# A change to a kernel

A Trainium2 kernel in Tile for eight cores. Each change is traced through the code before it is run; then its result is given, and at the end why.

## The inputs

From the reference program:

~~~python
kernel_name = 'mk_decoder_preln_d1_seqx_r4_c11409'
~~~

The reference program's inputs, by name, type and shape, before any split over the cores:

~~~text
x: bfloat16 [8, 256, 256]
ctx_768: bfloat16 [8, 256, 192]
L0_attn_W_qkvb: bfloat16 [256, 3088]
L0_attn_W_o: bfloat16 [1024, 256]
L0_attn_ln_g: bfloat16 [256]
L0_attn_ln_b: bfloat16 [256]
L0_xattn_Wq: bfloat16 [256, 1024]
L0_xattn_Wk: bfloat16 [192, 1024]
L0_xattn_Wv: bfloat16 [192, 1024]
L0_xattn_Wout: bfloat16 [1024, 256]
L0_xattn_bout: bfloat16 [256]
L0_ffn_router_w: bfloat16 [256, 8]
L0_ffn_w1: bfloat16 [8, 256, 1024]
L0_ffn_w2: bfloat16 [8, 1024, 256]
~~~

## The kernel

This version passes the check below.

~~~python
import numpy as np
from concourse import mybir
import concourse.bass as bass
BF = mybir.dt.bfloat16
F32 = mybir.dt.float32
U32 = mybir.dt.uint32
AF = mybir.ActivationFunctionType
OP = mybir.AluOpType
AX = mybir.AxisListType
MESH = ("core_a", "core_b", "hbm")
GROUPS = [list(range(8))]
def input_shard_spec():
    return {
        "L0_xattn_Wq": (None, MESH),
        "L0_xattn_Wk": (None, MESH),
        "L0_xattn_Wv": (None, MESH),
        "L0_ffn_w1": (MESH, None, None),
        "L0_ffn_w2": (MESH, None, None),
    }
def _consts():
    import ml_dtypes
    p = np.arange(128)
    t, b = p // 16, p % 16
    same_b = b[:, None] == b[None, :]
    strict = same_b & (t[:, None] < t[None, :])
    incl = same_b & (t[:, None] <= t[None, :])
    same_t = t[:, None] == t[None, :]
    l1 = same_t & (b[:, None] < b[None, :])
    u = t[:, None] < t[None, :]
    blk = np.zeros((128, 2))
    blk[:64, 0] = 1
    blk[64:, 1] = 1
    iota = np.broadcast_to(np.arange(1, 257), (128, 256))
    cb = np.concatenate([np.eye(128), -1.0 * strict, incl, blk, l1, u, same_t, np.ones((128, 128)), iota], axis=1)
    cf = np.concatenate([
        np.eye(128), np.ones((128, 128)),
        np.broadcast_to(np.arange(8), (128, 8)),
        1 + p[:, None] + 128 * np.arange(16)[None, :],
        np.broadcast_to(256.0 * np.arange(8) + 1, (128, 8)),
    ], axis=1)
    spread = np.zeros((8, 4, 2, 64))
    for h in range(8):
        spread[h, h // 2, h % 2] = 1
    own = np.zeros((8, 128, 256), np.float32)
    for c in range(8):
        m = np.zeros((2, 8, 8))
        m[:, :, c] = 1
        own[c, :, :128] = m.reshape(1, 128)
        m = np.zeros((2, 8, 8))
        m[:, c, :] = 1
        own[c, :, 128:] = m.reshape(1, 128)
    return (cb.astype(ml_dtypes.bfloat16), cf.astype(np.float32), own, spread.reshape(8, 512).astype(ml_dtypes.bfloat16))
def kernel(tc, ins, outs):
    nc = tc.nc
    out = outs[0]
    EPS = 1e-5
    GAP_LN = 9
    LAG = 2
    SM = 1.5 / float(np.sqrt(128.0))
    KN2 = (60.0 / (16.0 * SM)) ** 2
    cb_np, cf_np, own_np, cs_np = _consts()
    cb_d = nc.inline_tensor(cb_np)
    cf_d = nc.inline_tensor(cf_np)
    own_d = nc.inline_tensor(own_np)
    cs_d = nc.inline_tensor(cs_np)
    pid_a = nc.sync.partition_id()
    import contextlib
    import itertools
    with contextlib.ExitStack() as es:
        P = lambda name, bufs=1: es.enter_context(tc.sbuf_pool(name=name, bufs=bufs))
        wp = P("weights")
        st = P("state")
        tmp = P("tmp", 2)
        tmp3 = P("tmp3", 4)
        tmp1 = P("tmp1", 1)
        psS = es.enter_context(tc.psum_pool(name="psS", bufs=3))
        psO = es.enter_context(tc.psum_pool(name="psO", bufs=3))
        psM = es.enter_context(tc.psum_pool(name="psM", bufs=2))
        cur = {"p": "s"}
        def M(name, dt=F32, n=512, tag=None):
            tag = tag or cur["p"]
            pool = {"s": psS, "o": psO, "m": psM}[tag]
            return pool.tile([128, n], dt, name=name, tag=tag)
        zero = wp.tile([128, 512], BF, name="zero")
        nc.vector.memset(zero[:], 0.0)
        ones1 = wp.tile([1, 512], BF, name="ones1")
        nc.vector.memset(ones1[:], 1.0)
        neg1 = wp.tile([128, 1], F32, name="neg1")
        nc.vector.memset(neg1[:], -1.0)
        xt = [st.tile([128, 256], BF, name=f"xt{g}") for g in range(2)]
        def load_x(g):
            src = ins["x"][:, 128 * g:128 * g + 128, :].rearrange("t (b r) d -> t b r d", r=8)
            nc.sync.dma_start(out=xt[g][:], in_=src[:, :, bass.ds(pid_a, 1), :].rearrange("t b o d -> t (b o) d"))
        load_x(0)
        idt = wp.tile([128, 128], BF, name="idt")
        nc.scalar.dma_start(out=idt[:], in_=cb_d[:, 0:128])
        wqkv = [wp.tile([128, 2, 1544], BF, name=f"wqkv{hf}") for hf in range(2)]
        wsrc = ins["L0_attn_W_qkvb"].rearrange("(k p) n -> p k n", p=128)
        cm = wp.tile([128, 258], BF, name="cm")
        ctx = wp.tile([128, 16, 192], BF, name="ctx")
        csrc = ins["ctx_768"].rearrange("b s c -> (b s) c").rearrange("(p j) c -> p j c", j=16)
        for hf in range(2):
            for k in range(2):
                nc.sync.dma_start(out=wqkv[hf][:, k, :], in_=wsrc[:, k, 1544 * hf:1544 * hf + 1544])
            if hf == 0:
                nc.sync.dma_start(out=cm[:], in_=cb_d[:, 128:386])
        nc.sync.dma_start(out=ctx[:], in_=csrc)
        load_x(1)
        cb = wp.tile([128, 768], BF, name="cb")
        nc.sync.dma_start(out=cb[:], in_=cb_d[:, 386:1154])
        cf = wp.tile([128, 288], F32, name="cf")
        nc.sync.dma_start(out=cf[:], in_=cf_d[:, :])
        spread = wp.tile([8, 512], BF, name="spread")
        nc.sync.dma_start(out=spread[:], in_=cs_d[:, :])
        vecs = wp.tile([128, 3, 256], BF, name="vecs")
        for i, nme in enumerate(("L0_attn_ln_g", "L0_attn_ln_b", "L0_xattn_bout")):
            nc.sync.dma_start(out=vecs[:, i], in_=ins[nme].rearrange("(o n) -> o n", o=1).to_broadcast([128, 256]))
        wkv = wp.tile([96, 2, 2, 128], BF, name="wkv")
        for i, nme in enumerate(("L0_xattn_Wk", "L0_xattn_Wv")):
            nc.sync.dma_start(out=wkv[:, :, i], in_=ins[nme].rearrange("(k p) n -> p k n", p=96))
        wo = wp.tile([128, 8, 256], BF, name="wo")
        nc.sync.dma_start(out=wo[:], in_=ins["L0_attn_W_o"].rearrange("(k p) n -> p k n", p=128))
        wq = wp.tile([128, 2, 128], BF, name="wq")
        nc.sync.dma_start(out=wq[:], in_=ins["L0_xattn_Wq"].rearrange("(k p) n -> p k n", p=128))
        wout = wp.tile([128, 8, 256], BF, name="wout")
        nc.sync.dma_start(out=wout[:], in_=ins["L0_xattn_Wout"].rearrange("(k p) n -> p k n", p=128))
        rw = wp.tile([128, 2, 8], BF, name="rw")
        nc.sync.dma_start(out=rw[:], in_=ins["L0_ffn_router_w"].rearrange("(k p) n -> p k n", p=128))
        w1 = wp.tile([128, 2, 1024], BF, name="w1")
        nc.sync.dma_start(out=w1[:], in_=ins["L0_ffn_w1"][0].rearrange("(k p) n -> p k n", p=128))
        w2 = wp.tile([128, 8, 256], BF, name="w2")
        nc.sync.dma_start(out=w2[:], in_=ins["L0_ffn_w2"][0].rearrange("(k p) n -> p k n", p=128))
        own = wp.tile([128, 256], F32, name="own")
        nc.sync.dma_start(out=own[:], in_=own_d[bass.ds(pid_a, 1)].rearrange("o p n -> (o p) n"))
        rwc = wp.tile([128, 2, 8], F32, name="rwc")
        ident = idt[:]
        maskT = cm[:, 0:256]
        blk2 = cm[:, 256:258]
        L1m, Um, STm = cb[:, 0:128], cb[:, 128:256], cb[:, 256:384]
        ones_b = cb[:, 384:512]
        iota = cb[:, 512:768]
        identf = cf[:, 0:128]
        ones_f = cf[:, 128:256]
        iota8 = cf[:, 256:264]
        slotid = cf[:, 264:280]
        mh = wp.tile([128, 1], F32, name="mh")
        nc.gpsimd.memset(mh[:], -0.5)
        mhalf = mh[:]
        def center_router():
            pc = M("prw", tag="o")
            for k in range(2):
                nc.tensor.matmul(pc[:, 0:8], lhsT=ones_b, rhs=rw[:, k, :], start=(k == 0), stop=(k == 1))
            mn = wp.tile([128, 8], F32, name="rwmean")
            nc.vector.tensor_scalar(mn[:], pc[:, 0:8], 1.0 / 256, None, OP.mult)
            nc.vector.tensor_tensor(rwc[:], rw[:], mn[:].unsqueeze(1).to_broadcast([128, 2, 8]), OP.subtract)
        def rstd_of(src, nm):
            s6 = tmp.tile([128, 6], F32, name=f"s6{nm}", tag=f"s6{nm[-1]}")
            nc.vector.bn_stats(s6[:], src)
            mv = tmp.tile([128, 2], F32, name=f"mv{nm}", tag=f"mv{nm[-1]}")
            nc.vector.bn_aggr(mv[:], s6[:])
            ve = tmp.tile([128, 1], F32, name=f"ve{nm}", tag=f"ve{nm[-1]}")
            nc.vector.tensor_scalar(ve[:], mv[:, 1:2], EPS, None, OP.add)
            rs = tmp.tile([128, 1], F32, name=f"rs{nm}", tag=f"rs{nm[-1]}")
            nc.gpsimd.tensor_tensor(rs[:], ve[:], mhalf, OP.pow)
            return mv[:, 0:1], rs[:]
        h32 = [st.tile([128, 256], F32, name=f"h32{g}") for g in range(2)]
        hT = [st.tile([128, 2, 128], BF, name=f"hT{g}") for g in range(2)]
        phi = [[st.tile([128, 8, 128], BF, name=f"phi{g}{hf}") for hf in range(2)] for g in range(2)]
        Y = [[st.tile([128, 512], BF, name=f"Y{g}{hf}") for hf in range(2)] for g in range(2)]
        AT = [st.tile([128, 16, 256], BF, name=f"AT{g}", tag=f"AT{g}") for g in range(2)]
        gam = [[st.tile([128, 8], F32, name=f"gam{g}{hf}") for hf in range(2)] for g in range(2)]
        rmB = [[st.tile([128, 512], BF, name=f"rmB{g}{hf}") for hf in range(2)] for g in range(2)]
        x1 = [st.tile([128, 256], F32, name=f"x1{g}") for g in range(2)]
        x1nT = [st.tile([128, 2, 128], BF, name=f"x1nT{g}") for g in range(2)]
        xall = [st.tile([128, 8, 2, 128], BF, name=f"xall{g}") for g in range(2)]
        w4 = [wqkv[hf][:].rearrange("p k (h c) -> p k h c", c=193) for hf in range(2)]
        wqk = [wp.tile([128, 2, 2, 512], BF, name=f"wqk{hf}") for hf in range(2)]
        def run(gen):
            for _ in gen:
                pass
        def wqk_copy(hf, k, kq, eng):
            off = 64 - 64 * kq
            eng(wqk[hf][:, k, kq, :].rearrange("p (h c) -> p h c", c=64), w4[hf][:, k, :, off:off + 64])
        def transpose_to(dst, src_bf, nm):
            pt = M(f"pt{nm}", BF, 1024)
            for k in range(2):
                nc.tensor.transpose(pt[:, 128 * k:128 * k + 128], src_bf[:, 128 * k:128 * k + 128], ident)
            return nc.vector.tensor_copy(dst[:].rearrange("p k n -> p (k n)"), pt[:, :256])
        def fw_ln(g):
            s6 = tmp.tile([128, 6], F32, name=f"s6a{g}", tag=f"s6{g}")
            nc.vector.bn_stats(s6[:], xt[g][:])
            yield
            mv = tmp.tile([128, 2], F32, name=f"mva{g}", tag=f"mv{g}")
            nc.vector.bn_aggr(mv[:], s6[:])
            yield
            ve = tmp.tile([128, 1], F32, name=f"vea{g}", tag=f"ve{g}")
            nc.vector.tensor_scalar(ve[:], mv[:, 1:2], EPS, None, OP.add)
            rs = tmp.tile([128, 1], F32, name=f"rsa{g}", tag=f"rs{g}")
            nc.gpsimd.tensor_tensor(rs[:], ve[:], mhalf, OP.pow)
            yield
            hb = tmp1.tile([128, 256], BF, name=f"hb{g}", tag=f"hb{g}")
            nc.vector.tensor_scalar(hb[:], xt[g][:], mv[:, 0:1], rs[:], OP.subtract, OP.mult)
            nc.gpsimd.tensor_scalar(h32[g][:], xt[g][:], mv[:, 0:1], rs[:], OP.subtract, OP.mult)
            yield
            transpose_to(hT[g], hb, f"h{g}")
        def fw_front(g, hf, kqs=(0, 1)):
            for kq in kqs:
                pk = M(f"pk{g}{hf}{kq}")
                nc.tensor.matmul(pk[:], lhsT=ones1[:, 0:128], rhs=ones1[:], start=True, stop=True, skip_group_check=True)
                if g == 0:
                    yield
                for jj in range(4):
                    for k in range(2):
                        nc.tensor.matmul(pk[:, 128 * jj:128 * jj + 128], lhsT=wqk[hf][:, k, kq, 128 * jj:128 * jj + 128], rhs=hT[g][:, k, :], start=False, stop=True, skip_group_check=True)
                e1 = tmp.tile([128, 512], F32, name=f"e1{g}{hf}{kq}", tag=f"e1{g}")
                nc.scalar.activation(e1[:], pk[:], AF.Exp, bias=neg1[:])
                yield
                if True:
                    nc.vector.scalar_tensor_tensor(phi[g][hf][:, 4 * kq:4 * kq + 4, :].rearrange("p b n -> p (b n)"), e1[:], 1.0, pk[:], OP.min, OP.max)
                yield
        def fw_beta(g, hf):
            sb = M(f"sb{g}{hf}")
            for k in range(2):
                nc.tensor.matmul(sb[:, 0:8], lhsT=hT[g][:, k, :], rhs=w4[hf][:, k, :, 192], start=(k == 0), stop=(k == 1))
            be = tmp.tile([128, 8], F32, name=f"be{g}{hf}", tag=f"be{g}")
            nc.scalar.activation(be[:], sb[:, 0:8], AF.Tanh, scale=0.5)
            yield
            sm = M(f"sm{g}{hf}")
            for j in range(8):
                nc.tensor.matmul(sm[:, 2 * j:2 + 2 * j], lhsT=phi[g][hf][:, j, :], rhs=blk2, start=True, stop=True)
            nk = tmp.tile([128, 16], F32, name=f"nk{g}{hf}", tag=f"nk{g}")
            nc.vector.tensor_copy(nk[:], sm[:, 0:16])
            rr = rrs[g, hf] = tmp.tile([128, 16], F32, name=f"rr{g}{hf}", tag=f"rr{g}")
            nc.vector.reciprocal(rr[:], nk[:])
            if g == 0 and hf == 1:
                yield
            nc.vector.scalar_tensor_tensor(be[:], be[:], 1.0, rr[:, 0:8], OP.add, OP.mult)
            nc.vector.scalar_tensor_tensor(gam[g][hf][:], be[:], 0.5, rr[:, 0:8], OP.mult, OP.mult)
            nks[g, hf] = nk
        def fw_v(g, hf):
            pv = M(f"pv{g}{hf}")
            for k in range(2):
                nc.tensor.matmul(pv[:], lhsT=hT[g][:, k, :], rhs=w4[hf][:, k, :, 128:192], start=(k == 0), stop=(k == 1))
            yield
            nc.vector.tensor_tensor(Y[g][hf][:].rearrange("p (h d) -> p h d", d=64), pv[:].rearrange("p (h d) -> p h d", d=64),
                                    nks[g, hf][:, 0:8].unsqueeze(2).to_broadcast([128, 8, 64]), OP.mult)
        nks = {}
        apool = {}
        rrs = {}
        def fw_gram(g, hf):
            for jj in range(2):
                yield
                pg = [M(f"pg{g}{hf}{jj}{r}", tag=("m" if g else None)) for r in range(2)]
                for q in range(2):
                    j = 2 * jj + q
                    for r in range(2):
                        ph = phi[g][hf][64 * r:64 * r + 64]
                        nc.tensor.matmul(pg[r][:, 256 * q:256 * q + 256].rearrange("p (a n) -> p a n", a=2), lhsT=ph[:, j, :],
                                         rhs=ph.rearrange("p (a j) n -> p a j n", a=2)[:, :, j, :], start=True, stop=True)
                for r in range(2):
                    for q in range(2):
                        hh = 2 * (2 * jj + q) + r
                        h = 8 * hf + hh
                        if r == 1 and hf + jj + q < 3:
                            raw = tmp.tile([128, 256], BF, name=f"raw{g}{h}", tag=f"raw{g}")
                            nc.scalar.activation(raw[:], pg[r][:, 256 * q:256 * q + 256], AF.Copy, scale=gam[g][hf][:, hh:hh + 1])
                            apool[g] = nc.gpsimd.tensor_tensor(AT[g][:, h, :], raw[:], maskT, OP.mult)
                        else:
                            nc.vector.scalar_tensor_tensor(AT[g][:, h, :], pg[r][:, 256 * q:256 * q + 256], gam[g][hf][:, hh:hh + 1], maskT, OP.mult, OP.mult)
        def fw_scale(g, hf, rr):
            run(fw_scale2(g, hf, rr))
        def fw_scale2(g, hf, rr):
            pr = M(f"pr{g}{hf}")
            nc.tensor.transpose(pr[:8, 0:128], rr[:, 8:16], identf)
            rT = tmp1.tile([8, 128], BF, name=f"rT{g}{hf}", tag=f"rT{g}{hf}")
            nc.vector.tensor_scalar(rT[:], pr[:8, 0:128], 0.125, None, OP.mult)
            yield
            yield
            pb = M(f"pb{g}{hf}")
            for j in range(4):
                nc.tensor.matmul(pb[:, 128 * j:128 * j + 128], lhsT=spread[:, 128 * j:128 * j + 128], rhs=rT[:], start=True, stop=True)
            nc.scalar.copy(rmB[g][hf][:], pb[:])
        def fw_iter(g, f, it, nch):
            w = 1024 // nch
            fn = [tmp.tile([128, w], BF, name=f"f{g}{it}{c}", tag=f"f{g}{c}") for c in range(nch)]
            pfs = []
            for c in range(nch):
                pf = M(f"pf{g}{it}{c}", tag="so"[c % 2])
                pfs.append(pf)
                yv = Y[g][c * w // 512][:, (c * w) % 512:(c * w) % 512 + w]
                onact = c % 2
                if onact:
                    nc.tensor.matmul(pf[:, :w], lhsT=ident, rhs=yv, start=True, stop=True, skip_group_check=True)
                for hh in range(w // 64):
                    h = c * (w // 64) + hh
                    mm = nc.tensor.matmul(pf[:, 64 * hh:64 * hh + 64], lhsT=AT[g][:, h, 0:128], rhs=f[c][:, 64 * hh:64 * hh + 64],
                                     start=not onact, stop=True, skip_group_check=True)
                if onact:
                    nc.scalar.copy(fn[c][:], pf[:, :w])
                else:
                    nc.vector.tensor_tensor(fn[c][:], yv, pf[:, :w], OP.add)
            return fn, mm
        def fw_back(g, f, nch):
            w = 1024 // nch
            oT = tmp1.tile([128, 8, 128], BF, name=f"oT{g}", tag=f"oT{g}")
            for c in range(2):
                yield
                po = M(f"po{g}{c}")
                for jj in range(4):
                    for r in range(2):
                        h = 2 * (4 * c + jj) + r
                        o0 = 64 * h % w
                        nc.tensor.matmul(po[64 * r:64 * r + 64, 128 * jj:128 * jj + 128], lhsT=f[64 * h // w][:, o0:o0 + 64], rhs=AT[g][:, h, 128:256], start=True, stop=True, skip_group_check=True)
                nc.vector.tensor_tensor(oT[:, 4 * c:4 * c + 4].rearrange("p a b -> p (a b)"), po[:], rmB[g][c][:], OP.mult)
            for _ in range(2):
                yield
            pa = M(f"pa{g}")
            for j in range(8):
                nc.tensor.matmul(pa[:, :256], lhsT=oT[:, j, :], rhs=wo[:, j, :], start=(j == 0), stop=(j == 7))
            y = tmp1.tile([128, 256], F32, name=f"y{g}", tag=f"y{g}")
            nc.vector.tensor_tensor(y[:], h32[g][:], pa[:, :256], OP.add)
            mu, rs = rstd_of(y[:], f"b{g}")
            u = tmp1.tile([128, 256], F32, name=f"u{g}", tag=f"u{g}")
            nc.vector.scalar_tensor_tensor(u[:], y[:], mu, vecs[:, 0], OP.subtract, OP.mult)
            xb = tmp1.tile([128, 256], F32, name=f"xb{g}", tag=f"xb{g}")
            with tc.issue_after(apool[0].ins):
                nc.gpsimd.tensor_tensor(xb[:], xt[g][:], vecs[:, 1], OP.add)
            nc.vector.scalar_tensor_tensor(x1[g][:], u[:], rs, xb[:], OP.mult, OP.add)
            mu, rs = rstd_of(x1[g][:], f"c{g}")
            xn = tmp1.tile([128, 256], BF, name=f"xn{g}", tag=f"xn{g}")
            nc.vector.tensor_scalar(xn[:], x1[g][:], mu, rs, OP.subtract, OP.mult)
            for _ in range(GAP_LN):
                yield
            transpose_to(x1nT[g], xn, f"x{g}")
            with tc.collective(replica_groups=GROUPS, shared_outs=[xall[g][:]], sems=1) as cc:
                n = cc.remote_dma_broadcast_einops(xall[g][:], x1nT[g][:], remote_sem=cc.sems[0], repeat="R p k n -> S p R k n")
                cc.wait_inc(cc.sems[0], n, acquire=[xall[g][:]])
        ctxT = [st.tile([128, 2048], BF, name=f"ctxT{k}", tag=f"ctxT{k}") for k in range(2)]
        KT = st.tile([128, 2048], BF, name="KT")
        V = st.tile([128, 16, 129], BF, name="V")
        nc.gpsimd.memset(V[:, :, 128:129], 1.0)
        def ctx_t():
            for jj in range(4):
                for k in range(2):
                    pt = M(f"pc{jj}{k}", BF, 1024)
                    for q in range(4):
                        nc.tensor.transpose(pt[:96, 128 * q:128 * q + 128], ctx[:, 4 * jj + q, 96 * k:96 * k + 96], ident)
                    nc.scalar.copy(ctxT[k][:96, 512 * jj:512 * jj + 512], pt[:96, :512])
                    yield
        def kproj():
            for c in range(4):
                pk = M(f"pkk{c}", tag="m")
                for k in range(2):
                    nc.tensor.matmul(pk[:], lhsT=wkv[:, k, 0], rhs=ctxT[k][:96, 512 * c:512 * c + 512], start=(k == 0), stop=(k == 1))
                nc.scalar.copy(KT[:, 512 * c:512 * c + 512], pk[:])
                yield
        def vproj():
            for c in range(4):
                pk = M(f"pvv{c}", tag="o")
                for q in range(4):
                    j = 4 * c + q
                    for k in range(2):
                        nc.tensor.matmul(pk[:, 128 * q:128 * q + 128], lhsT=ctxT[k][:96, 128 * j:128 * j + 128], rhs=wkv[:, k, 1], start=(k == 0), stop=(k == 1))
                nc.scalar.copy(V[:, 4 * c:4 * c + 4, 0:128], pk[:].rearrange("p (a b) -> p a b", a=4))
                yield
        sno = [st.tile([128, 16], BF, name=f"sno{g}") for g in range(2)]
        reo = [st.tile([128, 8, 16], BF, name=f"reo{g}") for g in range(2)]
        for g in range(2):
            nc.gpsimd.memset(sno[g][:], 0.0)
        def guard():
            pm = M("pgm", tag="m")
            for k in range(2):
                nc.tensor.matmul(pm[:, :128], lhsT=wq[:, k, :], rhs=wq[:, k, :], start=(k == 0), stop=(k == 1))
            gm = tmp1.tile([128, 128], BF, name="gm", tag="gm")
            nc.scalar.copy(gm[:], pm[:, :128])
            kks = []
            for c in range(4):
                yield
                pk = M(f"pgk{c}", tag="m")
                nc.tensor.matmul(pk[:], lhsT=gm[:], rhs=KT[:, 512 * c:512 * c + 512], start=True, stop=True)
                kk = tmp1.tile([128, 512], BF, name=f"kk{c}", tag=f"kk{c}")
                nc.vector.tensor_tensor(kk[:], pk[:], KT[:, 512 * c:512 * c + 512], OP.mult)
                kks.append(kk)
            yield
            pn = M("pgn", tag="m")
            for c in range(4):
                for q in range(4):
                    nc.tensor.matmul(pn[:, 4 * c + q:4 * c + q + 1], lhsT=kks[c][:, 128 * q:128 * q + 128], rhs=ones_b[:, 0:1], start=True, stop=True, skip_group_check=True)
            km = tmp1.tile([128, 1], F32, name="km", tag="km")
            nc.vector.reduce_max(km[:], pn[:, 0:16], axis=AX.X)
            fl = tmp1.tile([128, 1], BF, name="fl", tag="fl")
            nc.vector.tensor_scalar(fl[:], km[:], KN2, None, OP.is_ge)
            yield
            pz = M("pgz", tag="m")
            nc.tensor.matmul(pz[:, 0:1], lhsT=ones_b, rhs=fl[:], start=True, stop=True)
            for g in range(2):
                nc.vector.tensor_scalar(sno[g][:, 8:9], pz[:, 0:1], 0.5, None, OP.is_ge)
        aT = [st.tile([128, 8, 128], BF, name=f"aT{g}") for g in range(2)]
        aR = [st.tile([128, 8, 128], BF, name=f"aR{g}") for g in range(2)]
        def qproj(g):
            qT = tmp1.tile([128, 2, 512], BF, name=f"qT{g}", tag=f"qT{g}")
            for c in range(2):
                pq = M(f"pq{g}{c}")
                for k in range(2):
                    nc.tensor.matmul(pq[:].rearrange("p (r n) -> p r n", r=4), lhsT=wq[:, k, :], rhs=xall[g][:, 4 * c:4 * c + 4, k, :], start=(k == 0), stop=(k == 1))
                nc.scalar.copy(qT[:, c], pq[:])
            return qT
        lastpr = [None]
        def attn(g, qT):
            po = [M(f"po{g}{b}", tag="o") for b in range(3)]
            for b in range(3):
                nc.tensor.matmul(po[b][:, 0:387], lhsT=zero[:, 0:128], rhs=zero[:, 0:387], start=True, stop=True, skip_group_check=True)
            prs = {}
            def scores(n):
                j, c = n // 2, n % 2
                pS = M(f"pS{g}{j}{c}", tag="s")
                nc.tensor.matmul(pS[:], lhsT=KT[:, 128 * j:128 * j + 128], rhs=qT[:, c, :], start=True, stop=True)
                prs[n] = lastpr[0] = tmp3.tile([128, 512], BF, name=f"pr{g}{j}{c}", tag="pr")
                nc.scalar.activation(prs[n][:], pS[:], AF.Exp, scale=SM)
            for n in range(LAG):
                scores(n)
            for n in range(32):
                if n + LAG < 32:
                    scores(n + LAG)
                j, c = n // 2, n % 2
                for rr in range(4):
                    r = 4 * c + rr
                    nc.tensor.matmul(po[r // 3][:, 129 * (r % 3):129 * (r % 3) + 129], lhsT=prs[n][:, 128 * rr:128 * rr + 128], rhs=V[:, j, :], start=False, stop=True, skip_group_check=True)
                yield
            rl = tmp.tile([128, 8], F32, name=f"rl{g}", tag=f"rl{g}")
            for b in range(3):
                nr = 3 if b < 2 else 2
                pv = po[b][:, 0:129 * nr].rearrange("p (r n) -> p r n", n=129)
                nc.vector.reciprocal(rl[:, 3 * b:3 * b + nr], pv[:, :, 128])
                if b == 2:
                    for r in range(6, 8):
                        nc.scalar.activation(aT[g][:, r, :], pv[:, r - 6, 0:128], AF.Copy, scale=rl[:, r:r + 1])
                    continue
                nc.vector.tensor_tensor(aT[g][:, 3 * b:3 * b + nr, :], pv[:, :, 0:128], rl[:, 3 * b:3 * b + nr].unsqueeze(2).to_broadcast([128, nr, 128]), OP.mult)
            exchange(g)
        def exchange(g):
            with tc.collective(replica_groups=GROUPS, shared_outs=[aR[g][:]], sems=1) as cc:
                n = cc.remote_dma_broadcast_einops(aR[g][:], aT[g][:], remote_sem=cc.sems[0], rearrange="R p S n -> S p R n")
                cc.wait_inc(cc.sems[0], n, acquire=[aR[g][:]])
        def attn_max(g):
            cur["p"] = "s"
            qT = tmp1.tile([128, 2, 512], BF, name=f"qT{g}", tag=f"qT{g}")
            for c in range(2):
                pq = M(f"fq{g}{c}")
                for k in range(2):
                    nc.tensor.matmul(pq[:].rearrange("p (r n) -> p r n", r=4), lhsT=wq[:, k, :], rhs=xall[g][:, 4 * c:4 * c + 4, k, :], start=(k == 0), stop=(k == 1))
                nc.vector.tensor_copy(qT[:, c], pq[:])
            for r in range(8):
                q = qT[:, r // 4, 128 * (r % 4):128 * (r % 4) + 128]
                m4 = tmp.tile([128, 4], F32, name=f"m4{g}{r}", tag="m4")
                for c in range(4):
                    pS = M(f"fS{g}{r}{c}")
                    nc.tensor.matmul(pS[:], lhsT=q, rhs=KT[:, 512 * c:512 * c + 512], start=True, stop=True)
                    nc.vector.reduce_max(m4[:, c:c + 1], pS[:], axis=AX.X)
                nb = tmp.tile([128, 1], F32, name=f"nb{g}{r}", tag="nb")
                nc.vector.reduce_max(nb[:], m4[:], axis=AX.X)
                nc.vector.tensor_scalar(nb[:], nb[:], -SM, None, OP.mult)
                po = M(f"fo{g}{r}", tag="o")
                for c in range(4):
                    pS = M(f"fT{g}{r}{c}")
                    nc.tensor.matmul(pS[:], lhsT=q, rhs=KT[:, 512 * c:512 * c + 512], start=True, stop=True)
                    pr = tmp3.tile([128, 512], BF, name=f"fp{g}{r}{c}", tag="pr")
                    nc.scalar.activation(pr[:], pS[:], AF.Exp, bias=nb[:], scale=SM)
                    pt = M(f"ft{g}{r}{c}", BF, 1024, tag="m")
                    for b in range(4):
                        nc.tensor.transpose(pt[:, 128 * b:128 * b + 128], pr[:, 128 * b:128 * b + 128], ident)
                    pT = tmp3.tile([128, 512], BF, name=f"fU{g}{r}{c}", tag="pr")
                    nc.vector.tensor_copy(pT[:], pt[:, 0:512])
                    for b in range(4):
                        nc.tensor.matmul(po[:, 0:129], lhsT=pT[:, 128 * b:128 * b + 128], rhs=V[:, 4 * c + b, :], start=(c + b == 0), stop=(c + b == 6))
                rl = tmp.tile([128, 1], F32, name=f"fl{g}{r}", tag="frl")
                nc.vector.reciprocal(rl[:], po[:, 128:129])
                nc.vector.tensor_scalar(aT[g][:, r, :], po[:, 0:128], rl[:], None, OP.mult)
            exchange(g)
        x2 = [st.tile([128, 256], F32, name=f"x2{g}") for g in range(2)]
        gate = [st.tile([128, 1], F32, name=f"gate{g}") for g in range(2)]
        snx = [st.tile([128, 256], BF, name=f"snx{g}") for g in range(2)]
        rex = {}
        fi = [st.tile([128, 1], F32, name=f"fi{g}") for g in range(2)]
        def warm(n, rhs, name, tag="m"):
            pw = M(name, tag=tag)
            for _ in range(n):
                nc.tensor.matmul(pw[:], lhsT=zero[:, 0:128], rhs=rhs, start=True, stop=True)
        def post(g):
            rex[g] = st.tile([128, 8, 256], BF, name=f"rex{g}", tag=f"rex{g}")
            xb = tmp1.tile([128, 256], F32, name=f"xc{g}", tag=f"xb{g}")
            nc.gpsimd.tensor_tensor(xb[:], x1[g][:], vecs[:, 2], OP.add)
            aX = tmp1.tile([128, 8, 128], BF, name=f"aX{g}", tag=f"oT{g}")
            for hf in range(2):
                paT = M(f"paT{g}{hf}", BF, 1024)
                for h in range(4):
                    nc.tensor.transpose(paT[:, 128 * h:128 * h + 128], aR[g][:, 4 * hf + h, :], ident)
                (nc.scalar.copy if hf else nc.vector.tensor_copy)(aX[:, 4 * hf:4 * hf + 4].rearrange("p a b -> p (a b)"), paT[:, 0:512])
            yield
            yield
            px = M(f"px{g}")
            for h in range(8):
                nc.tensor.matmul(px[:, :256], lhsT=aX[:, h, :], rhs=wout[:, h, :], start=(h == 0), stop=(h == 7))
            nc.vector.tensor_tensor(x2[g][:], xb[:], px[:, :256], OP.add)
            yield
            yield
            pt = M(f"ptf{g}")
            xT = tmp1.tile([128, 256], F32, name=f"xT{g}", tag=f"xT{g}")
            for k in range(2):
                nc.tensor.transpose(pt[:, 128 * k:128 * k + 128], x2[g][:, 128 * k:128 * k + 128], identf)
            nc.scalar.copy(xT[:], pt[:, :256])
            yield
            pL = M(f"pL{g}")
            for k in range(2):
                nc.tensor.matmul(pL[:, 0:8], lhsT=xT[:, 128 * k:128 * k + 128], rhs=rwc[:, k, :], start=(k == 0), stop=(k == 1))
            mu, rs = rstd_of(x2[g][:], f"d{g}")
            m8 = tmp.tile([128, 8], F32, name=f"m8{g}", tag=f"m8{g}")
            nc.vector.max(m8[:], pL[:, 0:8])
            i8 = tmp.tile([128, 8], U32, name=f"i8{g}", tag=f"i8{g}")
            nc.vector.max_index(i8[:], m8[:], pL[:, 0:8])
            nc.vector.tensor_copy(fi[g][:], i8[:, 0:1])
            nc.vector.tensor_scalar(sno[g][:, 0:8], iota8, fi[g][:], None, OP.is_equal)
            nc.vector.tensor_scalar(snx[g][:], x2[g][:], mu, rs, OP.subtract, OP.mult)
            with tc.collective(replica_groups=GROUPS, shared_outs=[reo[g][:], rex[g][:]], sems=2) as cc:
                n0 = cc.remote_dma_broadcast_einops(reo[g][:], sno[g][:], remote_sem=cc.sems[0], repeat="R p n -> S p R n")
                n1 = cc.remote_dma_broadcast_einops(rex[g][:], snx[g][:], remote_sem=cc.sems[1], repeat="R p n -> S p R n")
                cc.wait_inc(cc.sems[0], n0, acquire=[reo[g][:]])
                cc.wait_inc(cc.sems[1], n1, acquire=[rex[g][:]])
            nm = tmp.tile([128, 1], F32, name=f"nm{g}", tag=f"nm{g}")
            nc.vector.tensor_scalar(nm[:], m8[:, 0:1], -1.0, rs, OP.mult, OP.mult)
            ex = tmp.tile([128, 8], F32, name=f"ex{g}", tag=f"ex{g}")
            se = tmp.tile([128, 1], F32, name=f"se{g}", tag=f"se{g}")
            nc.scalar.activation(ex[:], pL[:, 0:8], AF.Exp, bias=nm[:], scale=rs, accum_out=se[:])
            nc.vector.reciprocal(gate[g][:], se[:])
            if g == 1:
                gd = tmp.tile([128, 8], F32, name="gd", tag=f"gd{g}")
                nc.scalar.activation(gd[:], ex[:], AF.Gelu_apprx_tanh)
        def moe(load_flag):
            OH = [reo[g][:, :, 0:8] for g in range(2)]
            tot = [tmp1.tile([128, 8], BF, name=f"tot{g}", tag=f"tot{g}") for g in range(2)]
            t1 = tmp1.tile([128, 128], F32, name="t1", tag="t1")
            oo = tmp1.tile([128, 128], F32, name="oo", tag="oo")
            pp = M("pp")
            pg = [pp[:, 64 * g:64 * g + 64].rearrange("p (r e) -> p r e", e=8) for g in range(2)]
            pa = pp[:, 0:128].rearrange("p (i e) -> p i e", e=8)
            v3 = lambda tl, g: tl[:, 64 * g:64 * g + 64].rearrange("p (r e) -> p r e", e=8)
            kw = dict(stop=True, skip_group_check=True)
            for g in range(2):
                with nc.allow_low_precision("small integer counts are exact in bf16"):
                    nc.vector.reduce_sum(tot[g][:], OH[g].rearrange("p r e -> p e r"), axis=AX.X)
                if g == 0:
                    nc.tensor.matmul(pa, lhsT=Um, rhs=tot[0][:].unsqueeze(1).to_broadcast([128, 16, 8]), start=True, **kw)
                    nc.tensor.matmul(pg[1], lhsT=STm, rhs=tot[0][:].unsqueeze(1).to_broadcast([128, 8, 8]), start=False, **kw)
                if g == 1 and load_flag:
                    warm(9, zero[:], "warm3")
                for r in range(7):
                    nc.tensor.matmul(pg[g][:, r + 1:, :], lhsT=ident, rhs=OH[g][:, r:r + 1, :].to_broadcast([128, 7 - r, 8]), start=False, **kw)
                nc.tensor.matmul(pg[g], lhsT=L1m, rhs=tot[g][:].unsqueeze(1).to_broadcast([128, 8, 8]), start=False, **kw)
                if g == 1:
                    nc.tensor.matmul(pa, lhsT=Um, rhs=tot[1][:].unsqueeze(1).to_broadcast([128, 16, 8]), start=False, **kw)
                nc.vector.tensor_tensor(v3(t1, g), OH[g], v3(own, g), OP.mult)
                nc.gpsimd.tensor_tensor(v3(oo, g), OH[g], v3(own[:, 128:256], g), OP.mult)
            pos = tmp1.tile([128, 128], F32, name="pos", tag="pos")
            nc.scalar.copy(pos[:], pp[:, 0:128])
            t2 = tmp1.tile([128, 128], F32, name="t2", tag="t2")
            nc.vector.scalar_tensor_tensor(t2[:], pp[:, 0:128], 1.0, t1[:], OP.add, OP.mult)
            pe = tmp1.tile([128, 16], F32, name="pe", tag="pe")
            nc.vector.reduce_sum(pe[:], t2[:].rearrange("p (i e) -> p i e", e=8), axis=AX.X)
            npe = tmp1.tile([128, 16], F32, name="npe", tag="npe")
            nc.gpsimd.tensor_scalar(npe[:], pe[:], -1.0, None, OP.mult)
            sel = st.tile([128, 16, 256], BF, name="sel", tag="AT0")
            onact = (5, 9, 13)
            for i in range(16):
                if i in onact:
                    ab = tmp.tile([128, 256], BF, name=f"ab{i}", tag="ab")
                    nc.scalar.activation(ab[:], iota, AF.Abs, bias=npe[:, i:i + 1])
                    nc.scalar.activation(sel[:, i, :], ab[:], AF.Relu, scale=-1.0, bias=1.0)
                else:
                    lastsel = nc.vector.tensor_scalar(sel[:, i, :], iota, pe[:, i:i + 1], None, OP.is_equal)
            if load_flag:
                warm(5, zero[:], "warm4")
            pX = [M(f"pX{k}", tag="o") for k in range(2)]
            for i in range(16):
                for k in range(2):
                    nc.tensor.matmul(pX[k][:, :256], lhsT=rex[i // 8][:, i % 8, 128 * k:128 * k + 128], rhs=sel[:, i, :], start=(i == 0), stop=(i == 15))
            xin = tmp1.tile([128, 2, 256], BF, name="xin", tag="xin")
            nc.vector.tensor_copy(xin[:, 0], pX[0][:, :256])
            nc.scalar.copy(xin[:, 1], pX[1][:, :256])
            bad = None
            if load_flag:
                fs = tmp1.tile([128, 1], F32, name="fs", tag="fs")
                nc.vector.reduce_sum(fs[:], reo[1][:, :, 8], axis=AX.X)
                fsi = tmp1.tile([128, 1], mybir.dt.int32, name="fsi", tag="fsi")
                nc.vector.tensor_copy(fsi[:], fs[:])
                bad = nc.values_load(fsi[0:1, 0:1], min_val=0, max_val=8)
            nc.gpsimd.tensor_tensor(oo[:], pos[:], oo[:], OP.mult)
            gi = tmp1.tile([128, 2], F32, name="gi", tag="gi")
            with tc.issue_after(lastsel.ins):
                nc.vector.tensor_reduce(gi[:], oo[:].rearrange("p (g j) -> p g j", g=2), axis=AX.X, op=OP.add)
            gb = tmp1.tile([128, 2], F32, name="gb", tag="gb")
            nc.vector.tensor_scalar(gb[:], gi[:], 256.0, 8192.0, OP.is_ge, OP.mult)
            nc.vector.tensor_tensor(gi[:], gi[:], gb[:], OP.add)
            dg = tmp1.tile([128, 2, 128], F32, name="dg", tag="dg")
            for g in range(2):
                nc.vector.tensor_scalar(gb[:, g:g + 1], fi[g][:], 256.0, 1.0, OP.mult, OP.add)
                nc.vector.tensor_tensor(gi[:, g:g + 1], gi[:, g:g + 1], gb[:, g:g + 1], OP.add)
                nc.vector.tensor_scalar(dg[:, g], identf, gi[:, g:g + 1], None, OP.mult)
            pG = M("pG", tag="m")
            nc.tensor.matmul(pG[:, :256], lhsT=ones_f, rhs=dg[:].rearrange("p g n -> p (g n)"), start=True, stop=True)
            gidx = tmp1.tile([128, 256], mybir.dt.float16, name="gidx", tag="gidx")
            nc.vector.tensor_copy(gidx[:], pG[:, :256])
            selT = st.tile([128, 16, 256], BF, name="selT", tag="AT1")
            for i in list(range(0, 16, 2)) + list(range(1, 16, 2)):
                nc.vector.tensor_scalar(selT[:, i, :], gidx[:], slotid[:, i:i + 1], None, OP.is_equal)
            yall = [st.tile([128, 8, 256], BF, name=f"yall{sb}", tag=f"ctxT{sb}") for sb in range(2)]
            hid = [tmp1.tile([128, 8, 128], BF, name=f"hid{sb}", tag=f"hid{sb}") for sb in range(2)]
            ysb = [tmp1.tile([128, 256], BF, name=f"ysb{sb}", tag=f"ysb{sb}") for sb in range(2)]
            for sb in range(2):
                for fb in range(2):
                    pH = M(f"pH{sb}{fb}")
                    for q in range(4):
                        f0 = 128 * (4 * fb + q)
                        for k in range(2):
                            nc.tensor.matmul(pH[:, 128 * q:128 * q + 128], lhsT=w1[:, k, f0:f0 + 128], rhs=xin[:, k, 128 * sb:128 * sb + 128], start=(k == 0), stop=(k == 1))
                    nc.scalar.activation(hid[sb][:, 4 * fb:4 * fb + 4, :].rearrange("p a b -> p (a b)"), pH[:], AF.Gelu_apprx_tanh)
            for sb in range(2):
                pY = M(f"pY{sb}", tag="m")
                for f in range(8):
                    nc.tensor.matmul(pY[:, :256], lhsT=hid[sb][:, f, :], rhs=w2[:, f, :], start=(f == 0), stop=(f == 7))
                nc.scalar.copy(ysb[sb][:], pY[:, :256])
            with tc.collective(replica_groups=GROUPS, shared_outs=[yall[0][:], yall[1][:]], sems=2) as cc:
                ns = [cc.remote_dma_broadcast_einops(yall[sb][:], ysb[sb][:], remote_sem=cc.sems[sb], repeat="R p n -> S p R n") for sb in range(2)]
                for sb in range(2):
                    cc.wait_inc(cc.sems[sb], ns[sb], acquire=[yall[sb][:]])
            fin = [tmp1.tile([128, 256], BF, name=f"fin{g}", tag=f"fin{g}") for g in range(2)]
            fall = [st.tile([128, 8, 256], BF, name=f"fall{g}", tag=f"rex{g}") for g in range(2)]
            if load_flag:
                warm(6, zero[:], "warm5")
            pF = [M(f"pF{g}") for g in range(2)]
            for sb in range(2):
                for g in range(2):
                    for i in range(8):
                        nc.tensor.matmul(pF[g][:, :256], lhsT=selT[:, 2 * i + sb, 128 * g:128 * g + 128], rhs=yall[sb][:, i, :], start=(sb == 0 and i == 0), stop=(sb == 1 and i == 7))
                    if sb:
                        nc.vector.scalar_tensor_tensor(fin[g][:], pF[g][:, :256], gate[g][:], x2[g][:], OP.mult, OP.add)
            with tc.collective(replica_groups=GROUPS, shared_outs=[fall[0][:], fall[1][:]], sems=2) as cc:
                ns = [cc.remote_dma_broadcast_einops(fall[g][:], fin[g][:], remote_sem=cc.sems[g], repeat="R p n -> S p R n") for g in range(2)]
                for g in range(2):
                    cc.wait_inc(cc.sems[g], ns[g], acquire=[fall[g][:]])
            for g in range(2):
                dst = out[:, 128 * g:128 * g + 128, :].rearrange("t (b r) d -> t b (r d)", r=8)
                (nc.sync if g else nc.scalar).dma_start(out=dst, in_=fall[g][:].rearrange("p r d -> p (r d)"))
            return bad
        def zip_run(a, b, ta, tb, start=0):
            for n, _ in enumerate(a):
                if n >= start:
                    cur["p"] = tb
                    next(b, None)
                cur["p"] = ta
            cur["p"] = tb
            run(b)
            cur["p"] = ta
        sc1 = []
        def pause(n):
            for _ in range(n):
                yield
        def h1_rest():
            f = Y[1]
            ch = [chain(c) for c in range(2)]
            next(sc1[0])
            next(gr[1][0], None)
            yield
            next(sc1[1])
            next(gr[1][1])
            yield
            next(gr[1][1])
            yield
            next(ch[0])
            yield
            next(gr[1][1], None)
            yield
            next(ch[0])
            yield
            n = 0
            for k in range(8):
                for _ in range(1 + k % 2):
                    next(ch[1 - n % 2], None)
                    n += 1
                if k in (4, 6):
                    run(sc1[k // 2 - 2])
                yield
            for x in ch:
                run(x)
            run(sc1[0])
            run(sc1[1])
            f = fin_f
            for _ in fw_back(1, f, 2):
                yield
        fin_f = [None, None]
        def chain(c):
            f = Y[1][c]
            for it in range(7):
                t = tmp.tile([128, 512], BF, name=f"f1{it}{c}", tag=f"f1{c}")
                pf = M(f"pf1{it}{c}")
                for hh in range(8):
                    nc.tensor.matmul(pf[:, 64 * hh:64 * hh + 64], lhsT=AT[1][:, 8 * c + hh, 0:128], rhs=f[:, 64 * hh:64 * hh + 64], start=True, stop=True, skip_group_check=True)
                nc.vector.tensor_tensor(t[:], Y[1][c][:], pf[:], OP.add)
                f = fin_f[c] = t
                yield
        def use(tag, gen, n=1):
            old, cur["p"] = cur["p"], tag
            for _ in range(n):
                next(gen, None)
            cur["p"] = old
        fr = [[[fw_front(g, hf, (kq,)) for kq in range(2)] for hf in range(2)] for g in range(2)]
        fb = [[fw_beta(g, hf) for hf in range(2)] for g in range(2)]
        fv = [[fw_v(g, hf) for hf in range(2)] for g in range(2)]
        ln = [fw_ln(g) for g in range(2)]
        ct, kp, vp, gd = ctx_t(), kproj(), vproj(), guard()
        gr = [[fw_gram(g, hf) for hf in range(2)] for g in range(2)]
        VC, SC = nc.vector.tensor_copy, nc.scalar.copy
        E = mybir.EngineType
        with tc.manual_schedule(engines={E.PE, E.Activation, E.DVE, E.Pool}):
            use("s", fr[0][0][0])
            use("s", fr[0][0][1])
            warm(8, zero[:], "warm0")
            use("s", ln[0], 5)
            for k in range(2):
                wqk_copy(0, k, 0, VC)
                wqk_copy(0, k, 1, SC)
            wqk_copy(1, 0, 0, VC)
            use("s", fr[0][0][0])
            use("s", fr[0][0][1])
            use("s", fr[0][0][0])
            use("s", fr[0][0][1])
            use("o", fb[0][0])
            use("o", fv[0][0])
            use("m", fr[0][1][0])
            use("m", fr[0][1][1])
            warm(3, zero[:], "warm6", "s")
            wqk_copy(1, 1, 0, SC)
            wqk_copy(1, 1, 1, VC)
            wqk_copy(1, 0, 1, VC)
            use("o", fb[0][0])
            use("m", fr[0][1][0])
            use("m", fr[0][1][1])
            use("m", fr[0][1][0])
            use("m", fr[0][1][1])
            use("s", gr[0][0], 2)
            use("o", fb[0][1])
            warm(3, zero[:], "warm8", "o")
            use("o", fb[0][1])
            use("o", fv[0][0])
            use("s", gr[0][0])
            use("o", fb[0][1])
            use("o", fv[0][1])
            use("o", fv[0][1])
            use("s", gr[0][1], 2)
            warm(2, zero[:], "warm9", "o")
            use("m", gr[0][1])
            use("o", ct, 1)
            warm(3, zero[:], "warm10", "o")
            cur["p"] = "s"
            f = [Y[0][c // 2][:, 256 * (c % 2):256 * (c % 2) + 256] for c in range(4)]
            sc = [fw_scale2(0, hf, rrs[0, hf]) for hf in range(2)]
            for it in range(7):
                f, mm = fw_iter(0, f, it, 4)
                use("m", ct)
                if it >= 1:
                    use("m", sc[(it - 1) // 3])
                use("m", ln[1], 1)
        with tc.manual_schedule(engines={E.PE}):
            bk = fw_back(0, f, 4)
            use("s", bk, 3)
            use("m", kp, 2)
            use("s", bk, 2)
            use("m", kp, 2)
            use("m", fr[1][0][0])
            use("m", fr[1][0][1])
            use("o", fb[1][0])
            use("o", vp, 2)
            run(bk)
            use("o", vp)
            use("m", fr[1][0][0])
            use("m", fr[1][0][1])
            use("s", fr[1][1][0])
            use("s", fr[1][1][1])
            use("o", fb[1][1])
            use("s", fr[1][1][0])
            use("s", fr[1][1][1])
            use("o", vp, 3)
            use("m", gd)
            use("m", fv[1][0])
            use("m", fb[1][0])
            use("m", fv[1][0])
            center_router()
            sc1 += [fw_scale2(1, hf, rrs[1, 0]) if hf == 0 else None for hf in range(2)]
            cur["p"] = "s"
            q0 = qproj(0)
            use("m", fv[1][1])
            use("m", fb[1][1])
            use("m", fv[1][1])
            sc1[1] = fw_scale2(1, 1, rrs[1, 1])
            use("m", gr[1][0], 2)
            cur["p"] = "s"
            zip_run(attn(0, q0), h1_rest(), "s", "m")
            use("m", gd, 2)
            q1 = qproj(1)
            zip_run(attn(1, q1), itertools.chain(gd, pause(2), post(0)), "s", "m", 1)
            cur["p"] = "s"
            warm(9, lastpr[0][:], "warm1")
            for n, _ in enumerate(post(1)):
                if n in (1, 3, 4):
                    warm(2 if n == 1 else 1, zero[:], f"warm2{n}")
            bad = moe(True)
        with tc.If(bad > 0):
            for g in range(2):
                attn_max(g)
            for g in range(2):
                run(post(g))
            moe(False)
~~~

## The check

Each version is built for the chip and then run in the instruction-level simulator with its race detector on. The run must end, and the outputs must be finite and agree with the reference within bounds. A version can fail by a data race, a semaphore race, a deadlock, NaN or inf, wrong values, a read of memory that it has not written, or a refusal by the build. The simulator fills memory that was never written with NaN and refuses most reads of bytes that still belong to an earlier tile. Tile gives a tile its slot at its first write; tiles of one tag take their slots in the order in which the code first writes them, while other ready work may be reordered; a deadlock over slots is found when the kernel is built. The race detector takes semaphore waits and drains, with what follows from them, as order. Queue order serves between TensorE's matmuls and transposes, except in the row-tile case below; on another engine it does not order a compute instruction's write after an earlier compute instruction's read, whatever the distance. It also counts as data races, when nothing orders them, two engines on one PSUM bank and 32-partition quadrant, reads included; two matmuls from different row tiles of one tiling mode into one bank and quadrant; and two Pool instructions in which different Q7 cores both read or both write the same 16 partitions, the cores being counted from each operand's start partition. A wait on an engine's compute instruction covers its earlier compute instructions. Most reads of SBUF or PSUM bytes last written under another tensor's name are refused, padding included.

## Change 1, to the kernel above

~~~diff
--- before.py
+++ after.py
@@ -147,7 +147,7 @@
         nc.gpsimd.memset(mh[:], -0.5)
         mhalf = mh[:]
         def center_router():
-            pc = M("prw", tag="o")
+            pc = M("prw", tag="m")
             for k in range(2):
                 nc.tensor.matmul(pc[:, 0:8], lhsT=ones_b, rhs=rw[:, k, :], start=(k == 0), stop=(k == 1))
             mn = wp.tile([128, 8], F32, name="rwmean")
@@ -215,7 +215,7 @@
                 e1 = tmp.tile([128, 512], F32, name=f"e1{g}{hf}{kq}", tag=f"e1{g}")
                 nc.scalar.activation(e1[:], pk[:], AF.Exp, bias=neg1[:])
                 yield
-                if True:
+                with after_x1n(g):
                     nc.vector.scalar_tensor_tensor(phi[g][hf][:, 4 * kq:4 * kq + 4, :].rearrange("p b n -> p (b n)"), e1[:], 1.0, pk[:], OP.min, OP.max)
                 yield
         def fw_beta(g, hf):
@@ -247,6 +247,9 @@
         nks = {}
         apool = {}
         rrs = {}
+        x1n_i = []
+        def after_x1n(g):
+            return tc.issue_after(x1n_i[0].ins) if g else contextlib.nullcontext()
         def fw_gram(g, hf):
             for jj in range(2):
                 yield
@@ -331,7 +334,7 @@
             nc.vector.tensor_scalar(xn[:], x1[g][:], mu, rs, OP.subtract, OP.mult)
             for _ in range(GAP_LN):
                 yield
-            transpose_to(x1nT[g], xn, f"x{g}")
+            x1n_i.append(transpose_to(x1nT[g], xn, f"x{g}"))
             with tc.collective(replica_groups=GROUPS, shared_outs=[xall[g][:]], sems=1) as cc:
                 n = cc.remote_dma_broadcast_einops(xall[g][:], x1nT[g][:], remote_sem=cc.sems[0], repeat="R p k n -> S p R k n")
                 cc.wait_inc(cc.sems[0], n, acquire=[xall[g][:]])
@@ -667,20 +670,30 @@
         def h1_rest():
             f = Y[1]
             ch = [chain(c) for c in range(2)]
+            for _ in range(2):
+                next(fv[1][1], None)
+                next(fb[1][1], None)
+                yield
+            sc1.extend(fw_scale2(1, hf, rrs[1, hf]) for hf in range(2))
+            next(gr[1][0])
+            next(gr[1][0])
+            yield
+            center_router()
+            next(gr[1][0], None)
+            yield
+            next(gd)
+            next(gr[1][1])
+            yield
+            next(gr[1][1])
+            yield
+            next(ch[0])
+            yield
+            next(gr[1][1], None)
+            yield
+            next(ch[0])
+            yield
             next(sc1[0])
-            next(gr[1][0], None)
-            yield
             next(sc1[1])
-            next(gr[1][1])
-            yield
-            next(gr[1][1])
-            yield
-            next(ch[0])
-            yield
-            next(gr[1][1], None)
-            yield
-            next(ch[0])
-            yield
             n = 0
             for k in range(8):
                 for _ in range(1 + k % 2):
@@ -780,7 +793,6 @@
             use("o", fb[1][0])
             use("o", vp, 2)
             run(bk)
-            use("o", vp)
             use("m", fr[1][0][0])
             use("m", fr[1][0][1])
             use("s", fr[1][1][0])
@@ -789,21 +801,12 @@
             use("s", fr[1][1][0])
             use("s", fr[1][1][1])
             use("o", vp, 3)
-            use("m", gd)
             use("m", fv[1][0])
             use("m", fb[1][0])
             use("m", fv[1][0])
-            center_router()
-            sc1 += [fw_scale2(1, hf, rrs[1, 0]) if hf == 0 else None for hf in range(2)]
             cur["p"] = "s"
             q0 = qproj(0)
-            use("m", fv[1][1])
-            use("m", fb[1][1])
-            use("m", fv[1][1])
-            sc1[1] = fw_scale2(1, 1, rrs[1, 1])
-            use("m", gr[1][0], 2)
-            cur["p"] = "s"
-            zip_run(attn(0, q0), h1_rest(), "s", "m")
+            zip_run(attn(0, q0), h1_rest(), "s", "m", -1)
             use("m", gd, 2)
             q1 = qproj(1)
             zip_run(attn(1, q1), itertools.chain(gd, pause(2), post(0)), "s", "m", 1)
~~~

### Trace

1. The diff, hunk by hunk.
 - `center_router`: the PSUM tile `prw` goes from tag "o" (3 bufs) to "m" (2 bufs).
 - `fw_front`: the `phi` write on VectorE sits under `after_x1n(g)`.
 - New `x1n_i` and `after_x1n`: `issue_after` for g=1, a null context for g=0.
 - `fw_back`: the return value of `transpose_to` is appended to `x1n_i`.
 - `h1_rest`: takes over `fv[1][1]`, `fb[1][1]`, the building of `sc1`, `gr[1][0]`, `center_router` and the first `gd` step; the two `sc1` first steps move later.
 - Main sequence: one `use("o", vp)`, the early `gd`, the router, the `sc1` setup and the `fv`/`fb`/`gr` calls are removed; `zip_run` starts at -1.

2. Does `prw` on "m" meet a full pool? Inside `zip_run`, `attn(0, q0)` takes `po = [M(..., tag="o") for b in range(3)]`, which are all three "o" slots until the end of the 32 trips. Nothing in `h1_rest` may therefore take "o". Its calls run with `cur["p"] = tb`, that is "m", and `guard` names tag "m" itself. `prw` is read once by VectorE (`mn`) and then freed. Its two matmuls use start on k=0 and stop on k=1, so the written bits are cleared at the start, as the Trainium skill's PSUM page asks. `rwc` is first read in `post(0)`, which is traced much later than the router. No "o" demand remains inside the zip.

3. Is `x1n_i[0]` set before it is indexed? For g=1, `fw_front` runs up to the `yield` after `e1` on its first step, with no extra yield since `if g == 0`. The first steps of `fr[1][0][0]` and `fr[1][0][1]` come before `run(bk)`; their second steps come after it, and `fr[1][1]` comes later still. `bk` takes 5 steps before `run(bk)`: the c=0 yield, the c=0 body, the c=1 body, pause 2, then `pa` and the first of the 9 gap yields. `run(bk)` then reaches the append. The list holds the `tensor_copy` result, and `.ins` is used on `apool[0]`'s result in the same manner. The name closes.

4. Can the new edge close a cycle? `phi` for g=1 waits to issue behind the copy of `x1nT[0]`. Meanwhile `pk100` and `pk101` hold both "m" slots. The copy needs `pt` from the "s" pool, `xn`, and the TensorE instructions ahead of it in the manual order. Those ahead are: kp's four chunks on "m", freed by ScalarE copies before the `pk` tiles; the `pk` matmuls, which need `hT[1]` (`ln[1]` had 7 steps for its 5); `sb` on "o", read by the tanh; and two `pvv` tiles on "o", freed by ScalarE. The "s" tiles `po00`, `po01` and `pa0` are freed by VectorE work that reads no g=1 `phi`. Nothing on this path wants "m" or `phi`, so the edge runs one way only.

5. `e1` for g=1 has tag `e11` with 2 bufs. The third `e1` is traced after the first two `phi` reads, so its slot frees in order.

6. Does dropping a `vp` step lose a chunk? `vproj` makes 4 chunks, one per step. 2 + 3 = 5 steps remain, and the fifth only ends the generator through `next(gen, None)`. V is full before `attn(0)`.

7. `h1_rest`, trip by trip. Step 1: `fv[1][1]` writes `pv11` ("m"); `fb[1][1]`, already past its tanh, writes `sm11` (the other "m" slot), makes `nk`, `rr`, `gam[1][1]`, and ends. Step 2: `fv[1][1]` writes `Y[1][1]` from `pv11` and `nks[1, 1]`; both slots free. `pv11` waits only on VectorE work fed by `sm11`, so two slots suffice.

8. Step 3 first extends `sc1`. The arguments `rrs[1, 0]` and `rrs[1, 1]` exist: the former from `use("m", fb[1][0])`, the latter from step 1. Tag `rr1` has 2 bufs and no third tile, so both can be held until the transposes. Then two steps of `gr[1][0]`: one empty, one for the jj=0 body with two "m" tiles. Step 4: router, then jj=1, so AT[1] heads 0 to 7 are in. Step 5: `next(gd)` makes `gm` and stops at its yield; the first `gr[1][1]` step is empty. Step 6: jj=0 of `gr[1][1]`. Step 7: `ch[0]`, trip 0, heads 0 to 7. Step 8: jj=1 of `gr[1][1]`, completing heads 8 to 15. Step 9: `ch[0]`, trip 1. Step 10: both `sc1` first steps, then k=0 starts `ch[1]`. Every `next` without a default meets a generator that still yields.

9. Gram writes come from the row tiles r=0 and r=1. Do they share a bank? `pg[r]` are separate tiles, hence separate banks. In `h1_rest`, each earlier occupant (`pv`, `sm` and `prw` among them) is released through its VectorE or ScalarE reader before the slot is rewritten, so a semaphore lies between.

10. The k loop: 1,2,1,2,1,2,1,2 gives 12 steps, alternating from `ch[1]`. `ch[1]` takes 6; `ch[0]` takes its last 5 trips and ends. `run(x)` finishes trip 6 of `ch[1]`, so `fin_f` holds both final tiles. `run(sc1[0])` at k=4 and `run(sc1[1])` at k=6 write `rmB[1][0]` and `rmB[1][1]` before `fw_back` reads them.

11. Do the collectives change order? `h1_rest` yields 9 + 8 = 17 times, plus 2 + 2 + 9 = 13 in `fw_back`: 30 in all, ending on the 31st step. `attn` yields 32 times, and start=-1 behaves like 0 because n begins at 0. So the broadcast into `xall[1]` is still traced before `exchange(0)`, which follows the 32nd yield. Before the change the count was 6 + 8 + 13 = 27, giving the same order.

12. `use("m", gd, 2)` finds `gd` after its first yield, so the `kk0` and `kk1` chunks follow; the remainder runs in the chain before `post(0)`, including `sno[g][:, 8:9]`. `qproj(0)` moves ahead of `fv[1][1]` and uses two "s" tiles freed by ScalarE. Its data `xall[0]` comes from the acquire; no peer's send depends on anything behind it.

13. Weighing: the riskiest new item is the edge that holds `phi` behind the `x1nT[0]` copy while both "m" slots are taken; the line `use("s", bk, 3)` and its successors up to `run(bk)` need no "m" after the `pk` tiles, which closes it. The router tag change answers the full "o" pool. No fault remains on the printed lines, and the forecast is a pass.

Verdict before the run: it passes the check (chance of passing: 90 in 100).

### Result

The version passed the check.

## Why change 1 passed

A near version deadlocked:

~~~text
concourse.bass_interp.DeadlockException: Deadlock detected!
Tile prw_1017 (needed by I-1018, InstMatmult from kernel.py::152) is waiting for a slot of tag 'o' of pool 'psO' (bufs=3); all of that tag's slots are held by po00_938, po01_939, po02_940.
If the tiles on a line above must be live at the same time, raise bufs= for their tag or give some of them another tag.
Core 0, ins I-1019, InstMatmult from kernel.py::152 deadlocked waiting for instruction I-1018, InstMatmult from kernel.py::152 to start in instruction I-1019
Core 0, ins I-1021, InstTensorScalarPtr from kernel.py::154 deadlocked waiting for instruction I-1019, InstMatmult from kernel.py::152 to complete in instruction I-1021
[cut]
~~~

From that version to this one:

~~~diff
--- before.py
+++ after.py
@@ -148,5 +148,5 @@
         mhalf = mh[:]
         def center_router():
-            pc = M("prw", tag="o")
+            pc = M("prw", tag="m")
             for k in range(2):
                 nc.tensor.matmul(pc[:, 0:8], lhsT=ones_b, rhs=rw[:, k, :], start=(k == 0), stop=(k == 1))
~~~

The riskiest spot is the router's PSUM slot. The change moves `center_router()` from before `attn(0, q0)` into `h1_rest`, so it runs between that attention's trips. `attn` first writes its three `po` tiles by zero matmuls, all `tag="o"`, and psO has `bufs=3`. They are released only after the reads that follow the 32nd trip. The second region fixes TensorE's order, so the router's matmuls stand ahead of the remaining attention matmuls.

With `tag="o"` the router would wait for slots that only those later matmuls can free. The near version differs in that one line, and its message says so: prw_1017, needed by I-1018, waits for tag 'o' of psO, "all of that tag's slots are held by po00_938, po01_939, po02_940". The rest of the cycle is cut from the message; it follows from the code.

`pc = M("prw", tag="m")` closes it: psM's two slots are used inside the zip only by short tiles, each freed by its ScalarE or VectorE reader. In the earlier kernel "o" was safe because the router ran before `attn(0, q0)` took its slots. The deciding rule is that a tile holds its slot from its first write until its last access, read or write; the tool's statement gives the first write, and the message shows the slots held.

On a chip. No chip run of this version is shown, and a pass in the simulator leaves that open.

The trace in hindsight. One clause is false, without weight for the verdict: step 12 says that `qproj(0)` moves ahead of `fv[1][1]`, but in the earlier kernel `q0 = qproj(0)` already stood before `use("m", fv[1][1])`; the calls that newly fall behind it include `center_router()` and the first `gd` step. Step 2 decided it: `po` fills all three "o" slots, so nothing in `h1_rest` may take "o", and the near version's message names those same three tiles. Recounted and right: 5 steps of `bk` before `run(bk)`, 4 chunks for 5 steps of `vp`, 12 steps in the k loop, 17 + 13 = 30 yields against 32, and 27 before the change. The pass settles step 4's doubt, that the `issue_after` edge could close a cycle while the `pk` tiles hold both "m" slots, and step 8's, that `rrs[1, 0]` and `rrs[1, 1]` survive until their transposes. No step rests on left-out lines.

To carry over. When a call that takes a PSUM tile moves into a stretch interleaved with a loop on a fixed TensorE order, count which tags have all of their slots held by that loop for its whole length and check that the moved tile uses another one.
